# Splitting the K and Q bf16-part spills to DRAM into one store per part, with the K_out and Q_out counts rescaled

A Trainium2 kernel in raw Bass, reviewed for correctness before it was run.

## The reference

~~~python
import numpy as np
import jax
import jax.numpy as jnp
def _softmax(x, axis=-1):
    return jax.nn.softmax(x, axis=axis)
def _gelu(x):
    return jax.nn.gelu(x, approximate=True)
def _silu(x):
    return jax.nn.silu(x)
def _sigmoid(x):
    return jax.nn.sigmoid(x)
def _layernorm(x, axis=-1, eps=1e-05):
    m = jnp.mean(x, axis=axis, keepdims=True)
    v = jnp.var(x, axis=axis, keepdims=True)
    return (x - m) / jnp.sqrt(v + eps)
def _scatter_add(tgt, idx, src, axis=0):
    return tgt.at[idx].add(src)
def _segment_sum(src, seg, n):
    return jax.ops.segment_sum(src, seg, n)
kernel_name = 'mk_decoder_postln_d1_seqx_r4_14c534'
def setup_inputs(seed: int=0):
    np.random.seed(seed)
    _w = jnp.asarray
    def _rec_inputs():
        import jax
        import jax.numpy as jnp
        _rk = jax.random.key(seed)
        x = 7.22e-05 + 1 * jax.random.normal(jax.random.fold_in(_rk, 1), (4, 512, 256), jnp.float32)
        _lenS = 512 - jax.random.randint(jax.random.fold_in(_rk, 7), (4,), 0, max(1, 512 // 4) + 1, jnp.int32)
        _lenS2 = 512 - jax.random.randint(jax.random.fold_in(_rk, 8), (4,), 0, max(1, 512 // 4) + 1, jnp.int32)
        _ctx_1024P = jax.random.normal(jax.random.fold_in(_rk, 11), (4, 16, 256), jnp.float32)
        _ctx_1024c = jax.random.dirichlet(jax.random.fold_in(_rk, 511), 0.3 * jnp.ones((16,), jnp.float32), (4, 512))
        _ctx_1024t = jnp.einsum('bsk,bkd->bsd', _ctx_1024c, _ctx_1024P)
        _ctx_1024t = _ctx_1024t * jax.lax.rsqrt(jnp.mean(jnp.square(_ctx_1024t)) + 1e-12) * 0.953939
        ctx_1024 = 4.13588e-05 + 0.999923 * (_ctx_1024t + 0.3 * jax.random.normal(jax.random.fold_in(_rk, 611), (4, 512, 256), jnp.float32))
        return (x, ctx_1024)
    x, ctx_1024 = _rec_inputs()
    def _L0_attn_setup():
        import jax, jax.numpy as jnp
        from jax import lax
        import numpy as np
        D = 256
        H = 16
        DK = D // 2 // H
        DV = D // H
        GATE_NORM = 16.0
        SCALE = DK ** (-0.5)
        EPS = 1e-05
        def _split_heads(x, dh):
            B, L, _ = x.shape
            return x.reshape(B, L, H, dh).transpose(0, 2, 1, 3)
        def _gla_scan(q, k, v, log_gate):
            B = q.shape[0]
            qt = jnp.moveaxis(q, 2, 0)
            kt = jnp.moveaxis(k, 2, 0)
            vt = jnp.moveaxis(v, 2, 0)
            gt = jnp.exp(jnp.moveaxis(log_gate, 2, 0))
            def step(state, inp):
                qq, kk, vv, gg = inp
                state = state * gg[..., None] + kk[..., :, None] * vv[..., None, :]
                out = jnp.einsum('bhd,bhde->bhe', qq, state)
                return (state, out)
            init = jnp.zeros((B, H, DK, DV), dtype=q.dtype)
            _, outs = lax.scan(step, init, (qt, kt, vt, gt))
            return jnp.moveaxis(outs, 0, 2)
        key = jax.random.key(seed)
        ks = jax.random.split(key, 10)
        s = 0.02
        return {'inputs': jax.random.normal(ks[0], (4, 1024, D), dtype=jnp.float32), 'Wq': jax.random.normal(ks[1], (D, D // 2), dtype=jnp.float32) * s, 'Wk': jax.random.normal(ks[2], (D, D // 2), dtype=jnp.float32) * s, 'Wg1': jax.random.normal(ks[3], (D, 16), dtype=jnp.float32) * s, 'Wg2': jax.random.normal(ks[4], (16, D // 2), dtype=jnp.float32) * s, 'Wv': jax.random.normal(ks[5], (D, D), dtype=jnp.float32) * s, 'Wg': jax.random.normal(ks[6], (D, D), dtype=jnp.float32) * s, 'bg': jax.random.normal(ks[7], (D,), dtype=jnp.float32) * s, 'Wo': jax.random.normal(ks[8], (D, D), dtype=jnp.float32) * s}
    _L0_attn_all = _L0_attn_setup()
    _L0_attn_in = {k: v for k, v in _L0_attn_all.items() if k in ('Wq', 'Wk', 'Wg1', 'Wg2', 'Wv', 'Wg', 'bg', 'Wo')}
    del _L0_attn_all
    def _L0_xattn_setup():
        import jax, jax.numpy as jnp
        import numpy as np
        EMBED = 256
        HEADS = 16
        HEAD_DIM = EMBED // HEADS
        key = jax.random.key(seed)
        ks = jax.random.split(key, 7)
        B, Sd, Se = (4, 512, 512)
        dec = jax.random.normal(ks[0], (B, Sd, EMBED), dtype=jnp.float32)
        enc = jax.random.normal(ks[1], (B, Se, EMBED), dtype=jnp.float32)
        scale = 1.0 / np.sqrt(EMBED)
        W_q = jax.random.normal(ks[2], (EMBED, EMBED), dtype=jnp.float32) * scale
        W_k = jax.random.normal(ks[3], (EMBED, EMBED), dtype=jnp.float32) * scale
        W_v = jax.random.normal(ks[4], (EMBED, EMBED), dtype=jnp.float32) * scale
        W_o = jax.random.normal(ks[5], (EMBED, EMBED), dtype=jnp.float32) * scale
        b_o = jax.random.normal(ks[6], (EMBED,), dtype=jnp.float32) * 0.01
        return {'decoder_input': dec, 'encoder_output': enc, 'W_q': W_q, 'W_k': W_k, 'W_v': W_v, 'W_o': W_o, 'b_o': b_o}
    _L0_xattn_all = _L0_xattn_setup()
    _L0_xattn_in = {k: v for k, v in _L0_xattn_all.items() if k in ('W_q', 'W_k', 'W_v', 'W_o', 'b_o')}
    del _L0_xattn_all
    def _L0_ffn_setup():
        import jax, jax.numpy as jnp
        import numpy as np
        DIM = 256
        def _reference_tuple_inner(x, W_r, W_k, W_v, mu_r, mu_k):
            B, T, C = x.shape
            x_prev = jnp.concatenate([jnp.zeros((B, 1, C), x.dtype), x[:, :-1, :]], axis=1)
            xr = mu_r * x + (1.0 - mu_r) * x_prev
            xk = mu_k * x + (1.0 - mu_k) * x_prev
            r = jax.nn.sigmoid(jnp.einsum('btc,dc->btd', xr, W_r))
            k = jnp.einsum('btc,dc->btd', xk, W_k)
            k_act = jnp.square(jax.nn.relu(k))
            out = r * jnp.einsum('btc,dc->btd', k_act, W_v)
            new_state = x[:, -1, :]
            return (out, new_state)
        key = jax.random.key(seed)
        ks = jax.random.split(key, 6)
        B, T, C = (8, 512, DIM)
        x = jax.random.normal(ks[0], (B, T, C), dtype=jnp.float32)
        s = 1.0 / np.sqrt(C)
        W_r = jax.random.uniform(ks[1], (C, C), jnp.float32, -s, s)
        W_k = jax.random.uniform(ks[2], (C, C), jnp.float32, -s, s)
        W_v = jax.random.uniform(ks[3], (C, C), jnp.float32, -s, s)
        mu_r = jax.random.uniform(ks[4], (C,), jnp.float32)
        mu_k = jax.random.uniform(ks[5], (C,), jnp.float32)
        return {'x': x, 'W_r': W_r, 'W_k': W_k, 'W_v': W_v, 'mu_r': mu_r, 'mu_k': mu_k}
    _L0_ffn_all = _L0_ffn_setup()
    _L0_ffn_in = {k: v for k, v in _L0_ffn_all.items() if k in ('W_r', 'W_k', 'W_v', 'mu_r', 'mu_k')}
    del _L0_ffn_all
    return {'x': x, 'ctx_1024': ctx_1024, 'L0_attn_Wq': _L0_attn_in['Wq'], 'L0_attn_Wk': _L0_attn_in['Wk'], 'L0_attn_Wg1': _L0_attn_in['Wg1'], 'L0_attn_Wg2': _L0_attn_in['Wg2'], 'L0_attn_Wv': _L0_attn_in['Wv'], 'L0_attn_Wg': _L0_attn_in['Wg'], 'L0_attn_bg': _L0_attn_in['bg'], 'L0_attn_Wo': _L0_attn_in['Wo'], 'L0_xattn_W_q': _L0_xattn_in['W_q'], 'L0_xattn_W_k': _L0_xattn_in['W_k'], 'L0_xattn_W_v': _L0_xattn_in['W_v'], 'L0_xattn_W_o': _L0_xattn_in['W_o'], 'L0_xattn_b_o': _L0_xattn_in['b_o'], 'L0_ffn_W_r': _L0_ffn_in['W_r'], 'L0_ffn_W_k': _L0_ffn_in['W_k'], 'L0_ffn_W_v': _L0_ffn_in['W_v'], 'L0_ffn_mu_r': _L0_ffn_in['mu_r'], 'L0_ffn_mu_k': _L0_ffn_in['mu_k']}
def reference(x, ctx_1024, L0_attn_Wq, L0_attn_Wk, L0_attn_Wg1, L0_attn_Wg2, L0_attn_Wv, L0_attn_Wg, L0_attn_bg, L0_attn_Wo, L0_xattn_W_q, L0_xattn_W_k, L0_xattn_W_v, L0_xattn_W_o, L0_xattn_b_o, L0_ffn_W_r, L0_ffn_W_k, L0_ffn_W_v, L0_ffn_mu_r, L0_ffn_mu_k):
    import jax
    import jax.numpy as jnp
    def _L0_attn_ref(inputs, Wq, Wk, Wg1, Wg2, Wv, Wg, bg, Wo):
        import jax, jax.numpy as jnp
        from jax import lax
        import numpy as np
        D = 256
        H = 16
        DK = D // 2 // H
        DV = D // H
        GATE_NORM = 16.0
        SCALE = DK ** (-0.5)
        EPS = 1e-05
        def _split_heads(x, dh):
            B, L, _ = x.shape
            return x.reshape(B, L, H, dh).transpose(0, 2, 1, 3)
        def _gla_scan(q, k, v, log_gate):
            B = q.shape[0]
            qt = jnp.moveaxis(q, 2, 0)
            kt = jnp.moveaxis(k, 2, 0)
            vt = jnp.moveaxis(v, 2, 0)
            gt = jnp.exp(jnp.moveaxis(log_gate, 2, 0))
            def step(state, inp):
                qq, kk, vv, gg = inp
                state = state * gg[..., None] + kk[..., :, None] * vv[..., None, :]
                out = jnp.einsum('bhd,bhde->bhe', qq, state)
                return (state, out)
            init = jnp.zeros((B, H, DK, DV), dtype=q.dtype)
            _, outs = lax.scan(step, init, (qt, kt, vt, gt))
            return jnp.moveaxis(outs, 0, 2)
        B, L, _ = inputs.shape
        q = _split_heads(inputs @ Wq, DK)
        k = _split_heads(inputs @ Wk * SCALE, DK)
        kg = _split_heads(inputs @ Wg1 @ Wg2, DK)
        v = _split_heads(inputs @ Wv, DV)
        gate = jax.nn.silu(inputs @ Wg + bg)
        log_gate = jax.nn.log_sigmoid(kg) / GATE_NORM
        o = _gla_scan(q, k, v, log_gate)
        mu = jnp.mean(o, axis=-1, keepdims=True)
        var = jnp.var(o, axis=-1, keepdims=True)
        o = (o - mu) * lax.rsqrt(var + EPS)
        o = o.transpose(0, 2, 1, 3).reshape(B, L, D)
        return gate * o @ Wo
    def _L0_xattn_ref(decoder_input, encoder_output, W_q, W_k, W_v, W_o, b_o):
        import jax, jax.numpy as jnp
        import numpy as np
        EMBED = 256
        HEADS = 16
        HEAD_DIM = EMBED // HEADS
        B, Sd, E = decoder_input.shape
        Se = encoder_output.shape[1]
        Q = (decoder_input @ W_q).reshape(B, Sd, HEADS, HEAD_DIM)
        K = (encoder_output @ W_k).reshape(B, Se, HEADS, HEAD_DIM)
        V = (encoder_output @ W_v).reshape(B, Se, HEADS, HEAD_DIM)
        scores = jnp.einsum('bqhd,bkhd->bhqk', Q, K) / jnp.sqrt(jnp.float32(HEAD_DIM))
        attn = jax.nn.softmax(scores, axis=-1)
        out = jnp.einsum('bhqk,bkhd->bqhd', attn, V).reshape(B, Sd, E)
        return out @ W_o + b_o
    def _L0_ffn_ref(x, W_r, W_k, W_v, mu_r, mu_k):
        import jax, jax.numpy as jnp
        import numpy as np
        DIM = 256
        def _reference_tuple_inner(x, W_r, W_k, W_v, mu_r, mu_k):
            B, T, C = x.shape
            x_prev = jnp.concatenate([jnp.zeros((B, 1, C), x.dtype), x[:, :-1, :]], axis=1)
            xr = mu_r * x + (1.0 - mu_r) * x_prev
            xk = mu_k * x + (1.0 - mu_k) * x_prev
            r = jax.nn.sigmoid(jnp.einsum('btc,dc->btd', xr, W_r))
            k = jnp.einsum('btc,dc->btd', xk, W_k)
            k_act = jnp.square(jax.nn.relu(k))
            out = r * jnp.einsum('btc,dc->btd', k_act, W_v)
            new_state = x[:, -1, :]
            return (out, new_state)
        return _reference_tuple_inner(x, W_r, W_k, W_v, mu_r, mu_k)[0]
    x = _layernorm(x + _L0_attn_ref(x, L0_attn_Wq, L0_attn_Wk, L0_attn_Wg1, L0_attn_Wg2, L0_attn_Wv, L0_attn_Wg, L0_attn_bg, L0_attn_Wo), axis=-1)
    x = _layernorm(x + _L0_xattn_ref(x, ctx_1024, L0_xattn_W_q, L0_xattn_W_k, L0_xattn_W_v, L0_xattn_W_o, L0_xattn_b_o), axis=-1)
    x = _layernorm(x + _L0_ffn_ref(x, L0_ffn_W_r, L0_ffn_W_k, L0_ffn_W_v, L0_ffn_mu_r, L0_ffn_mu_k), axis=-1)
    return x
_drawn_inputs = setup_inputs
def setup_inputs(seed=0):
    import zlib
    import numpy as np
    out = dict(_drawn_inputs(seed))
    spreads = {}
    factors = {'L0_attn_Wg1': 59.397,
     'L0_attn_Wg2': 56.03,
     'L0_attn_bg': 8.0,
     'L0_xattn_b_o': 6.118,
     'L0_ffn_W_r': 2.796,
     'L0_ffn_mu_r': 6.584}
    for name, (base, spread) in spreads.items():
        noise = np.random.default_rng([zlib.crc32(name.encode()), seed]).standard_normal(out[name].shape)
        drawn = base * np.exp(spread * noise) if base else spread * noise
        out[name] = jnp.asarray(drawn.astype(out[name].dtype))
    for name, factor in factors.items():
        out[name] = (out[name] * factor).astype(out[name].dtype)
    return out
~~~

## The kernel before

This version passed the check below.

Parts that the change does not touch are left out, as marked.

~~~python
from contextlib import ExitStack
import concourse.bass as bass
from concourse import mybir
ALU = mybir.AluOpType
ACT = mybir.ActivationFunctionType
F32 = mybir.dt.float32
BF16 = mybir.dt.bfloat16
AX = mybir.AxisListType
P = 128
B, S, D = 4, 512, 256
H = 16
DK, DV = 8, 16
HD = 16
ND = D // P
NT = S // P
NG = H // 4
EPS = 1e-5
LAG = 5
SLOTS_K = [0, 0, 1, 1, 0, 2]
SLOTS_Q = [0, 1, 0, 1, 2, 0]
NS = 16 * len(SLOTS_K)
NR = NS + 3
STEPS = range(-2, B + 2)
def stages(s):
    return [x if 0 <= x < B else None for x in (s + 2, s + 1, s, s - 1, s - 2)]
SIDE_USES = {
    (0, 0): ("V0", "b", 2), (0, 1): ("V1", "b", 1),
# ... lines 28 to 36 left out
def scan_slot(s):
    return 5 if s == -1 else 8
def scan_bank(s, name):
    if name[0] == "o":
        return 7 if s < 0 else 0
    return 5 + int(name[2:]) % 2 if s < 0 else 2
MAXIMA = {}
for _which, _slot, _quarters, _heads in (("b", 0, 10 * NT, range(LAG, H)), ("o", 10, 5 * NT, range(LAG))):
# ... lines 45 to 48 left out
PARTS = {(2, 3): ("b", 1), (6, 2): ("b", 2), (10, 1): ("b", 3), (14, 0): ("o", 0)}
ROWS = {(3, 2): ("b", 1), (6, 3): ("b", 2), (10, 3): ("b", 3), (14, 3): ("o", 0)}
# ... lines 51 to 81 left out
USES = number_uses()
BANK = {name: use[0] for (name, _), use in USES.items()}
FIRST = 1
def count(per, b, n):
    return b * per + (n + FIRST)
def build(nc, t):
    ctx = ExitStack()
    with ctx:
        def sb(name, shape, dt=F32):
            return ctx.enter_context(nc.sbuf_tensor(name, shape, dt))
        counting = []
        def sem(name):
            counting.append(ctx.enter_context(nc.semaphore(name)))
            return counting[-1]
        banks = [ctx.enter_context(nc.psum_tensor(f"bank{i}", [P, 512], F32)) for i in range(8)]
# ... lines 97 to 132 left out
        VB = sb("VB", [3 * H, DV, S], BF16)
        kz = sb("kz", [P, 3, S])
        ab = sb("ab", [P, 3, S])
        U = sb("U", [P, 2, S])
# ... lines 137 to 144 left out
        full32 = sb("full32", [P, ND, S])
        parts = sb("parts", [P, 3, ND, S], BF16)
        cT = sb("cT", [P, ND, S])
        KS = sb("KS", [NR, H, S], BF16)
        QS = sb("QS", [NR, H, S], BF16)
        Vs = sb("Vs", [P, NT, H, 32])
        MX = sb("MX", [P, H * NT])
        MR = sb("MR", [P, 2, 16])
        MP = sb("MP", [P, 8, 16], BF16)
        mrow = sb("mrow", [48, P], BF16)
        PT = sb("PT", [P, 2, NT, S])
        den = sb("den", [P, S])
        OT = sb("OT", [P, NG, S])
# ... lines 158 to 168 left out
        w_in = ctx.enter_context(nc.semaphore("w_in"))
        w2_in = ctx.enter_context(nc.semaphore("w2_in"))
        cst = ctx.enter_context(nc.semaphore("cst"))
        ks_set = ctx.enter_context(nc.semaphore("ks_set"))
        xT_in = sem("xT_in"); xt_in = sem("xt_in"); cT_in = sem("cT_in")
        v_hi = sem("v_hi"); v_r1 = sem("v_r1"); v_mid = sem("v_mid"); v_lo = sem("v_lo")
        v_in = sem("v_in")
        kz_abs = sem("kz_abs"); kz_exp = sem("kz_exp"); kz_ln = sem("kz_ln")
        kz_ls = sem("kz_ls"); decay = sem("decay")
        z_abs = sem("z_abs"); z_exp = sem("z_exp"); z_ln = sem("z_ln"); z_ls = sem("z_ls"); z_sig = sem("z_sig")
        gate_z = sem("gate_z")
        s_done = sem("s_done"); p_done = sem("p_done"); r_done = sem("r_done")
        o_sq = sem("o_sq"); o_rs = sem("o_rs"); o_gate = sem("o_gate"); gated = sem("gated")
        st_done = [sem(f"st{n}_done") for n in range(3)]
        mv_done = [sem(f"mv{n}_done") for n in range(3)]
        ve_done = [sem(f"ve{n}_done") for n in range(3)]
        rs_done = [sem(f"rs{n}_done") for n in range(3)]
        x1_done = sem("x1_done"); x1b_done = sem("x1b_done")
        K_hi = sem("K_hi"); K_r1 = sem("K_r1"); K_mid = sem("K_mid"); K_lo = sem("K_lo"); K_out = sem("K_out")
        Q_hi = sem("Q_hi"); Q_r1 = sem("Q_r1"); Q_mid = sem("Q_mid"); Q_lo = sem("Q_lo"); Q_out = sem("Q_out")
        K_in = [sem(f"K_in{g}") for g in range(NG)]
        Q_in = [sem(f"Q_in{g}") for g in range(NG)]
        m_step = sem("m_step"); m_parts = sem("m_parts"); m_in = sem("m_in")
        pv_done = sem("pv_done"); d_sh = sem("d_sh"); d_ln = sem("d_ln"); d_inv = sem("d_inv"); normal = sem("normal")
        x2_done = sem("x2_done"); mix_p = sem("mix_p"); mix_done = sem("mix_done")
        r_abs = sem("r_abs"); r_exp = sem("r_exp"); r_ln = sem("r_ln"); r_ls = sem("r_ls"); r_sig = sem("r_sig")
        ka2 = sem("ka2"); f_mul = sem("f_mul"); x3_done = sem("x3_done"); o_out = sem("o_out")
        loads = [(wv, "wv"), (wg1, "wg1"), (wg2, "wg2"), (vsel32, "vsel"), (wq, "wq"), (wk, "wk"), (wg, "wg"),
                 (bg, "bg"), (ident, "ident"), (mur, "mur"), (muk, "muk"), (hsel, "hsel"), (mavg, "mavg")]
        loads2 = [(xwk, "xwk"), (wo, "wo"), (xwq, "xwq"), (xwv, "xwv"), (xwo, "xwo"),
                  (fwr, "fwr"), (fwk, "fwk"), (fwv, "fwv")]
        W_ALL = 16 * len(loads)
        W2_ALL = 16 * (len(loads2) + 1)
        CST = 9
        out_v = t["out"].rearrange("b (t p) d -> b p t d", p=P)
        xtok_v = t["x"].rearrange("b (t p) d -> b p t d", p=P)
        def full_of(name, b):
            bank, _, signal = USES.get((name, b), (0, 0, 0))
            return full[bank], signal + FIRST
        def free_for(name, b):
            bank, use, _ = USES[name, b]
            return free[bank], use - 1 + FIRST
        def read(name, b):
            bank, use, _ = USES[name, b]
            return free[bank], use + FIRST
        def bank_of(name, b):
            return BANK[name] if b is None else USES[name, b][0]
        def filled(name, b=None):
            return full[bank_of(name, b)]
        def emptied(name, b=None):
            return free[bank_of(name, b)]
        def bank(name, b=None):
            return banks[bank_of(name, b)]
        def tokens(name):
            return bank(name)[:, :].rearrange("p (t n) -> p t n", t=2)
        block = ctx.enter_context(nc.Block())
        @block.sync
        def _(sp):
            sp.dma_start(xT[:, :, :], t["xT"][0]).then_inc(xT_in, 16)
            for dst, name in loads:
                sp.dma_start(dst[tuple(slice(None) for _ in dst.shape)], t[name]).then_inc(w_in, 16)
            for s in counting:
                sp.sem_inc(s, FIRST)
            sp.dma_start(cT[:, :, :], t["cT"][0]).then_inc(cT_in, 16)
            for dst, name in loads2:
                sp.dma_start(dst[tuple(slice(None) for _ in dst.shape)], t[name]).then_inc(w2_in, 16)
            sp.dma_start(xbo[:, :], t["xbo"][None, :].broadcast_to([P, D])).then_inc(w2_in, 16)
            sp.dma_start(xtok[:, :, :], xtok_v[0]).then_inc(xt_in, 16)
            def keys_in(b, g):
                sp.wait_ge(ks_set, 3)
                sp.wait_ge(K_out, count(16, b, 16))
                sp.wait_ge(*full_of(f"s{4 * g + 3}.2", b - 1))
                sp.wait_ge(*full_of(f"s{4 * g + 3}.3", b - 1))
                for s, part in enumerate(SLOTS_K):
                    heads = t["k_parts"][b, part, g // 2].rearrange("(h d) n -> d h n", d=HD)
                    sp.dma_start(KS[HD * s:HD * s + HD, 4 * g:4 * g + 4, :],
                                 heads[:, 4 * (g % 2):4 * (g % 2) + 4, :]).then_inc(K_in[g], 16)
            def queries_in(b, g):
                sp.wait_ge(Q_out, count(16, b, 16))
                sp.wait_ge(*full_of(f"s{4 * g + 3}.2", b - 1))
                sp.wait_ge(*full_of(f"s{4 * g + 3}.3", b - 1))
                for s, part in enumerate(SLOTS_Q):
                    heads = t["q_parts"][b, part, g // 2].rearrange("(h d) n -> d h n", d=HD)
                    sp.dma_start(QS[HD * s:HD * s + HD, 4 * g:4 * g + 4, :],
                                 heads[:, 4 * (g % 2):4 * (g % 2) + 4, :]).then_inc(Q_in[g], 16)
            for s in STEPS:
                r, o, b, f, e = stages(s)
                if b is not None:
                    keys_in(b, NG - 1)
                    queries_in(b, NG - 1)
                if o is not None and b is not None:
                    sp.wait_ge(*full_of("V1", b))
                    sp.dma_start(cT[:, :, :], t["cT"][o]).then_inc(cT_in, 16)
                if e is not None:
                    sp.wait_ge(x3_done, count(NT, e, NT))
                    sp.dma_start(out_v[e], y3[:, :, :]).then_inc(o_out, 16)
                if r is not None:
                    sp.wait_ge(*full_of(f"vb{DV - 1}", r - 1))
                    sp.wait_ge(*full_of(f"vb{DV - 2}", r - 1))
                    for p, part in enumerate((v_hi, v_mid, v_lo)):
                        sp.wait_ge(part, count(1, r, 1))
                        for m in range(ND):
                            sp.dma_start(VB[H * p + 8 * m:H * p + 8 * m + 8, :, :], parts[:, p, m, :]).then_inc(v_in, 16)
                if o is not None:
                    sp.wait_ge(K_lo, count(1, o, 1))
                    sp.dma_start(t["k_parts"][o].rearrange("s t p n -> p s t n"), parts[:, :, :, :]).then_inc(K_out, 16)
                    keys_in(o, 0)
                    if o + 1 < B:
                        sp.wait_ge(x1_done, count(NT, o, NT))
                        sp.dma_start(xtok[:, :, :], xtok_v[o + 1]).then_inc(xt_in, 16)
                if o is not None:
                    keys_in(o, 1)
                    sp.wait_ge(Q_lo, count(1, o, 1))
                    sp.dma_start(t["q_parts"][o].rearrange("s t p n -> p s t n"), parts[:, :, :, :]).then_inc(Q_out, 16)
                    queries_in(o, 0)
                    queries_in(o, 1)
                if r is not None and r + 1 < B:
                    sp.wait_ge(*full_of("gz1", r))
                    sp.dma_start(xT[:, :, :], t["xT"][r + 1]).then_inc(xT_in, 16)
                if o is not None:
                    keys_in(o, 2)
                    queries_in(o, 2)
            sp.wait_ge(o_out, 16 * B + FIRST)
            sp.wait_ge(K_out, 16 * B + FIRST)
            sp.wait_ge(Q_out, 16 * B + FIRST)
        @block.tensor
        def _(pe):
            pe.wait_ge(w_in, W_ALL)
            pe.wait_ge(cst, CST)
            def project(out, w_of, x_of):
                for k in range(ND):
                    ins = pe.matmul(out, w_of(k), x_of(k), start=(k == 0), stop=(k == ND - 1))
                return ins
            def by_feature(name, b, w, m, x):
                pe.wait_ge(*free_for(name, b))
                project(bank(name)[:, :], lambda k: w[:, k, m * P:(m + 1) * P], lambda k: x[:, k, :]).then_inc(filled(name), 1)
            def by_token(name, b, x, w, m, tiles=ND):
                pe.wait_ge(*free_for(name, b))
                for half in range(2):
                    tt = 2 * m + half
                    for k in range(tiles):
                        ins = pe.matmul(bank(name)[:, half * D:(half + 1) * D], x[:, k, tt * P:(tt + 1) * P],
                                        w[:, k, :], start=(k == 0), stop=(k == tiles - 1))
                ins.then_inc(filled(name), 1)
            def turn(name, b, x, m):
                pe.wait_ge(*free_for(name, b))
                for tt in range(NT):
                    ins = pe.transpose(bank(name)[:, tt * P:(tt + 1) * P], x[:, tt, m * P:(m + 1) * P], ident[:, :])
                ins.then_inc(filled(name), 1)
            def broadcast_value(a, e):
                if e == 0:
                    pe.wait_ge(v_in, count(96, a, 96))
                pe.wait_ge(*free_for(f"vb{e}", a))
                pe.matmul(bank(f"vb{e}", a)[:, :], vsel[:, :], VB[:, e, :], start=True, stop=True).then_inc(filled(f"vb{e}", a), 1)
            def reduce_step(a, e):
                g, j, i = e // 8, (e % 8) // 2, e % 2
                pe.wait_ge(p_done, count(DV, a, e + 1))
                if e % 8 == 0:
                    pe.wait_ge(*free_for(f"o{g}", a))
                pe.matmul(bank(f"o{g}", a)[32 * j:32 * j + 32, :], hsel[:, i, :], Pq[:, e % 2, :],
                          start=(i == 0), stop=(i == 1)).then_inc(r_done, 1)
            def max_rows(b, g):
                pe.wait_ge(m_parts, count(NG, b, g + 1))
                pe.wait_ge(*free_for(f"mr{g}", b))
                pe.transpose(bank(f"mr{g}")[:, 0:P // 2].bitcast(BF16),
                             MP[:, :, :].rearrange("p s n -> p (s n)"), identb[:, :]).then_inc(filled(f"mr{g}"), 1)
            def max_tile(b, h, i):
                if h % 4 == 0 and i == 0:
                    pe.wait_ge(K_in[h // 4], count(96, b, 96))
                    pe.wait_ge(Q_in[h // 4], count(96, b, 96))
                n = f"m{h}.{i}"
                pe.wait_ge(*free_for(n, b))
                pe.matmul(bank(n)[:, :], QS[0:NS, h, i * P:(i + 1) * P], KS[0:NS, h, :],
                          start=True, stop=True).then_inc(filled(n), 1)
            def score_tile(b, h, i):
                if i == 0 and h % 4 == 0:
                    pe.wait_ge(m_in, count(16 * NG, b, 16 * (h // 4 + 1)))
                n = f"s{h}.{i}"
                pe.wait_ge(*free_for(n, b))
                pe.matmul(bank(n)[:, :], KS[0:NR, h, i * P:(i + 1) * P], QS[0:NR, h, :],
                          start=True, stop=True).then_inc(filled(n), 1)
            def value_tile(b, h, i):
                g, j = h // 4, h % 4
                pe.wait_ge(*read(f"s{h}.{i}", b))
                if h == 0 and i == 0:
                    pe.wait_ge(*read("V0", b))
                    pe.wait_ge(*read("V1", b))
                if j == 0 and i == 0:
                    pe.wait_ge(*free_for(f"pv{g}", b))
                ins = pe.matmul(bank(f"pv{g}")[32 * j:32 * j + 32, :], Vs[:, i, h, :], PT[:, h % 2, i, :],
# ... lines 359 to 421 left out
            def feed_forward(f, at):
                if at == (2, 0):
                    pe.wait_ge(normal, count(NG, f, NG))
                    by_token("y0", f, OT, xwo, 0, NG)
                if at == (2, 1):
                    by_token("y1", f, OT, xwo, 1, NG)
                if at == (4, 0):
                    pe.wait_ge(x2_done, count(NT, f, NT))
                    turn("t0", f, x2, 0)
                if at == (4, 1):
                    turn("t1", f, x2, 1)
                if at == (5, 3):
                    pe.wait_ge(mix_done, count(2, f, 1))
                    by_token("r0", f, xr, fwr, 0)
                if at == (6, 2):
                    by_token("r1", f, xr, fwr, 1)
                if at == (8, 1):
                    pe.wait_ge(mix_done, count(2, f, 2))
                    by_feature("f0", f, fwk, 0, xk)
                if at == (8, 3):
                    by_feature("f1", f, fwk, 1, xk)
                if at == (11, 3):
                    pe.wait_ge(ka2, count(2, f, 2))
                    by_token("w0", f, ka, fwv, 0)
                if at == (12, 3):
                    by_token("w1", f, ka, fwv, 1)
            for s in STEPS:
                r, o, b, f, e = stages(s)
                stage = {"r": r, "o": o, "b": b, "f": f, "e": e}
                for n in range(H):
                    for i in range(NT):
                        if b is not None:
                            score_tile(b, n, i)
                        if r is not None:
                            projecting(r, (n, i), n - scan_slot(s))
                        if o is not None:
                            gated_end(o, (n, i), n + H - scan_slot(s - 1))
                        if f is not None:
                            feed_forward(f, (n, i))
                        if b is not None and n == 0 and i < 2:
                            by_token(f"V{i}", b, cT, xwv, i)
                        for which, h, tile in MAXIMA.get((n, i), []):
                            if stage[which] is not None:
                                max_tile(stage[which], h, tile)
                        if (n, i) in ROWS and stage[ROWS[n, i][0]] is not None:
                            max_rows(stage[ROWS[n, i][0]], ROWS[n, i][1])
                        if n >= 1 and b is not None:
                            value_tile(b, n - 1, i)
                        if n == 0 and f is not None:
                            value_tile(f, H - 1, i)
        @block.scalar
        def _(act):
            act.preload_act_table_set("natural_log_exp_and_others")
            act.wait_ge(w_in, W_ALL)
            act.wait_ge(cst, CST)
            def projecting(r, at, slot):
                if at in ((1, 2), (1, 3)):
                    m = at[1] - 2
                    act.wait_ge(*full_of(f"gv{m}", r))
                    if m == 0:
                        act.wait_ge(Q_lo, count(1, r - 2, 1) if r >= 2 else FIRST)
                    act.activation(full32[:, m, :], bank(f"gv{m}")[:, :], ACT.Copy).then_inc(emptied(f"gv{m}"), 1)
                if at == (1, 3):
                    act.wait_ge(*read("gv0", r))
                    act.wait_ge(*read("gv1", r))
                    act.wait_ge(Q_out, count(16, r - 2, 16) if r >= 2 else FIRST)
                    act.activation(parts[:, 0, :, :], full32[:, :, :], ACT.Copy).then_inc(v_hi, 1)
                if at == (2, 0):
                    act.wait_ge(*full_of("gg1", r))
                    act.activation(kg1[:, :], bank("gg1")[0:16, :], ACT.Copy).then_inc(emptied("gg1"), 1)
                if at == (2, 3):
                    act.wait_ge(v_r1, count(1, r, 1))
                    act.activation(parts[:, 1, :, :], full32[:, :, :], ACT.Copy).then_inc(v_mid, 1)
                if at == (3, 1):
                    act.wait_ge(*full_of("gg", r))
                    act.activation(kz[:, 0, :], bank("gg")[:, :], ACT.Copy).then_inc(emptied("gg"), 1)
                if at == (3, 2):
                    act.wait_ge(*full_of("gq", r))
                    act.wait_ge(p_done, count(DV, r, 0))
                    act.activation(qT[:, :], bank("gq")[:, :], ACT.Copy).then_inc(emptied("gq"), 1)
                if at == (3, 3):
                    act.wait_ge(*full_of("gk", r))
                    act.wait_ge(s_done, count(DV, r, 0))
                    act.activation(kT[:, :], bank("gk")[:, :], ACT.Copy, scale=float(DK) ** -0.5).then_inc(emptied("gk"), 1)
                if at == (3, 3):
                    act.wait_ge(*read("gg", r))
                    act.wait_ge(s_done, count(DV, r, 0))
                    act.activation(ab[:, 0, :], kz[:, 0, :], ACT.Abs).then_inc(kz_abs, 1)
                if at == (4, 0):
                    act.wait_ge(kz_abs, count(1, r, 1))
                    act.activation(ab[:, 0, :], ab[:, 0, :], ACT.Exp, scale=-1.0).then_inc(kz_exp, 1)
                if at == (4, 1):
                    act.wait_ge(kz_exp, count(1, r, 1))
                    act.activation(ab[:, 0, :], ab[:, 0, :], ACT.Ln, bias=one[:, :]).then_inc(kz_ln, 1)
                if at == (5, 1):
                    act.wait_ge(kz_ls, count(1, r, 1))
                    act.activation(ab[:, 0, :], ab[:, 0, :], ACT.Exp, scale=1.0 / 16.0).then_inc(decay, 1)
                if at in ((10, 2), (11, 1)):
                    m = at[0] - 10
                    act.wait_ge(*full_of(f"gz{m}", r))
                    act.wait_ge(o_gate, count(1, r, 0))
                    act.activation(kz[:, 1 + m, :], bank(f"gz{m}")[:, :], ACT.Identity,
                                   bias=bg[:, m:m + 1]).then_inc(emptied(f"gz{m}"), 1)
                if at == (11, 2):
                    act.wait_ge(*read("gz0", r))
                    act.wait_ge(*read("gz1", r))
                    act.wait_ge(gated, count(1, r, 0))
                    act.activation(ab[:, 1:3, :], kz[:, 1:3, :], ACT.Abs).then_inc(z_abs, 1)
                if at == (12, 0):
                    act.wait_ge(z_abs, count(1, r, 1))
                    act.activation(ab[:, 1:3, :], ab[:, 1:3, :], ACT.Exp, scale=-1.0).then_inc(z_exp, 1)
                if at == (12, 3):
                    act.wait_ge(z_exp, count(1, r, 1))
                    act.activation(ab[:, 1:3, :], ab[:, 1:3, :], ACT.Ln, bias=one[:, :]).then_inc(z_ln, 1)
                if (slot, at[1]) == (5, 0):
                    act.wait_ge(r_done, count(DV, r, 8))
                    act.wait_ge(*full_of("gy1", r - 1))
                    act.activation(oS[:, 0, :], bank("o0", r)[:, :], ACT.Copy).then_inc(emptied("o0", r), 1)
            def gated_end(o, at):
                if at == (0, 3):
                    act.wait_ge(z_ls, count(1, o, 1))
                    act.activation(ab[:, 1:3, :], ab[:, 1:3, :], ACT.Exp).then_inc(z_sig, 1)
                if at == (0, 2):
                    act.wait_ge(r_done, count(DV, o, DV))
                    act.activation(oS[:, 1, :], bank("o1", o)[:, :], ACT.Copy).then_inc(emptied("o1", o), 1)
                if at == (2, 1):
                    act.wait_ge(*read("mean", o))
                    act.activation(sq[:, :, :], oS[:, :, :], ACT.Square).then_inc(o_sq, 1)
                if at == (3, 0):
                    act.wait_ge(*full_of("var", o))
                    act.wait_ge(gate_z, count(1, o, 1))
                    act.activation(rsd, bank("var")[:, :], ACT.Ln, bias=eps[:, :]).then_inc(emptied("var"), 1)
                    act.wait_ge(*read("var", o))
                    act.activation(rsd, rsd, ACT.Exp, scale=-0.5).then_inc(o_rs, 1)
                if at == (4, 0):
                    for m in range(ND):
                        act.wait_ge(*full_of(f"K{m}", o))
                        act.wait_ge(v_lo, count(1, min(o + 1, B - 1), 1))
                        act.activation(full32[:, m, :], bank(f"K{m}")[:, :], ACT.Copy).then_inc(emptied(f"K{m}"), 1)
                    act.wait_ge(*read("K0", o))
                    act.wait_ge(*read("K1", o))
                    act.wait_ge(v_in, count(96, min(o + 1, B - 1), 96))
                    act.wait_ge(Q_out, count(16, o, 0))
                    act.activation(parts[:, 0, :, :], full32[:, :, :], ACT.Copy).then_inc(K_hi, 1)
                if at == (5, 0):
                    act.wait_ge(K_r1, count(1, o, 1))
                    act.activation(parts[:, 1, :, :], full32[:, :, :], ACT.Copy).then_inc(K_mid, 1)
                if at == (6, 2):
                    for m in range(ND):
                        act.wait_ge(*full_of(f"gt{m}", o))
                        act.wait_ge(*full_of("Q1", o - 1))
                        act.activation(x1T[:, m, :], bank(f"gt{m}")[:, :], ACT.Copy).then_inc(emptied(f"gt{m}"), 1)
                if at == (7, 2):
                    for m in range(ND):
                        act.wait_ge(*full_of(f"Q{m}", o))
                        act.wait_ge(K_lo, count(1, o, 1))
                        act.activation(full32[:, m, :], bank(f"Q{m}")[:, :], ACT.Copy,
                                       scale=float(HD) ** -0.5).then_inc(emptied(f"Q{m}"), 1)
                    act.wait_ge(*read("Q0", o))
                    act.wait_ge(*read("Q1", o))
                    act.wait_ge(K_out, count(16, o, 16))
                    act.activation(parts[:, 0, :, :], full32[:, :, :], ACT.Copy).then_inc(Q_hi, 1)
                if at == (8, 1):
                    act.wait_ge(Q_r1, count(1, o, 1))
                    act.activation(parts[:, 1, :, :], full32[:, :, :], ACT.Copy).then_inc(Q_mid, 1)
            def feed_forward(f, at):
                if at == (4, 2):
                    for m in range(ND):
                        act.wait_ge(*full_of(f"t{m}", f))
                        act.wait_ge(mix_done, count(2, f, 0))
                        act.activation(x2T[:, m, 1:S + 1], bank(f"t{m}")[:, :], ACT.Copy).then_inc(emptied(f"t{m}"), 1)
                if at in ((6, 1), (7, 0)):
                    m = at[0] - 6
                    act.wait_ge(*full_of(f"r{m}", f))
                    act.wait_ge(o_out, count(16, f, 0))
                    act.activation(rl[:, 2 * m:2 * m + 2, :], tokens(f"r{m}"), ACT.Copy).then_inc(emptied(f"r{m}"), 1)
                if at == (8, 1):
                    act.wait_ge(*read("r1", f))
                    act.wait_ge(x3_done, count(NT, f, 0))
                    act.activation(ra[:, :, :], rl[:, :, :], ACT.Abs).then_inc(r_abs, 1)
                if at == (9, 0):
                    act.wait_ge(r_abs, count(1, f, 1))
                    act.activation(ra[:, :, :], ra[:, :, :], ACT.Exp, scale=-1.0).then_inc(r_exp, 1)
                if at == (9, 2):
                    act.wait_ge(r_exp, count(1, f, 1))
                    act.activation(ra[:, :, :], ra[:, :, :], ACT.Ln, bias=one[:, :]).then_inc(r_ln, 1)
                if at in ((8, 3), (9, 1)):
                    m = at[0] - 8
                    act.wait_ge(*full_of(f"f{m}", f))
                    act.wait_ge(*full_of("w1", f - 1))
                    act.activation(ka[:, m, :], bank(f"f{m}")[:, :], ACT.Relu).then_inc(emptied(f"f{m}"), 1)
                    act.wait_ge(*read(f"f{m}", f))
                    act.activation(ka[:, m, :], ka[:, m, :], ACT.Square).then_inc(ka2, 1)
                if at == (10, 3):
                    act.wait_ge(r_ls, count(1, f, 1))
                    act.activation(ra[:, :, :], ra[:, :, :], ACT.Exp).then_inc(r_sig, 1)
            def max_rows(b, g):
                act.wait_ge(*full_of(f"mr{g}", b))
                act.wait_ge(m_in, count(16 * NG, b, 16 * g))
                act.activation(mrow[:, :], bank(f"mr{g}")[0:48, 0:P // 2].bitcast(BF16), ACT.Copy).then_inc(emptied(f"mr{g}"), 1)
                act.wait_ge(*read(f"mr{g}", b))
                act.dma_start(QS[NS:NR, 4 * g:4 * g + 4, :], mrow[:, :]).then_inc(m_in, 16)
            def exp_tile(b, h, i):
                n = f"s{h}.{i}"
                act.wait_ge(*full_of(n, b))
                if i == 0:
                    act.wait_ge(pv_done, FIRST + max(H * b + h - 1, 0))
                act.activation(PT[:, h % 2, i, :], bank(n)[:, :], ACT.Exp).then_inc(emptied(n), 1)
            def unload(b, g):
                act.wait_ge(pv_done, count(H, b, 4 * (g + 1)))
                act.wait_ge(*full_of("y1", b - 1))
                act.activation(OT[:, g, :], bank(f"pv{g}")[:, :], ACT.Copy).then_inc(emptied(f"pv{g}"), 1)
            def invert(b, g):
                act.wait_ge(d_sh, count(NG, b, g + 1))
                act.activation(den[:, :], den[:, :], ACT.Ln).then_inc(d_ln, 1)
                act.wait_ge(d_ln, count(NG, b, g + 1))
                act.activation(den[:, :], den[:, :], ACT.Exp, scale=-1.0).then_inc(d_inv, 1)
            for s in STEPS:
                r, o, b, f, e = stages(s)
                stage = {"r": r, "o": o, "b": b, "f": f, "e": e}
                for n in range(H):
                    group = ((f, NG - 1) if n == 1 else (b, n // 4 - 1)) if n % 4 == 1 else (None, None)
                    for i in range(NT):
                        if i == 0 and group[0] is not None:
                            unload(*group)
                        if r is not None:
# ... lines 648 to 666 left out
        def _(dve):
# ... lines 668 to 680 left out
            def first_rest(hi, r1, b):
                dve.wait_ge(hi, count(1, b, 1))
                dve.tensor_tensor(full32[:, :, :], full32[:, :, :], parts[:, 0, :, :], ALU.subtract).then_inc(r1, 1)
            def second_rest(mid, lo, b):
                dve.wait_ge(mid, count(1, b, 1))
                dve.tensor_tensor(parts[:, 2, :, :], full32[:, :, :], parts[:, 1, :, :], ALU.subtract).then_inc(lo, 1)
            def statistics(n, src, b):
                for tt in range(NT):
# ... lines 689 to 699 left out
            def projecting(r, at, slot):
# ... lines 701 to 709 left out
                if 0 <= slot < DV // 2:
                    e = 2 * slot + i // 2
                    if i % 2 == 0:
# ... lines 713 to 715 left out
                        dve.tensor_tensor(U[:, e % 2, :], kT[:, :], bank(f"vb{e}", r)[:, :], ALU.mult).then_inc(emptied(f"vb{e}", r), 1)
                    else:
                        dve.wait_ge(*read(f"vb{e}", r))
                        if e == 1 or e == 0:
# ... lines 720 to 723 left out
            def gated_end(o, at):
                if at == (4, 1):
                    first_rest(K_hi, K_r1, o)
                if at == (7, 3):
                    first_rest(Q_hi, Q_r1, o)
                if at == (8, 2):
                    second_rest(Q_mid, Q_lo, o)
                if at == (0, 1):
                    dve.wait_ge(z_ln, count(1, o, 1))
# ... lines 733 to 797 left out
            def max_tile(b, h, i):
                n = f"m{h}.{i}"
                dve.wait_ge(*full_of(n, b))
                if h % 4 == 0 and i == 0:
                    dve.wait_ge(m_parts, count(NG, b - 1, h // 4 + 1) if b else FIRST)
                dve.tensor_reduce(MX[:, NT * h + i:NT * h + i + 1], bank(n)[:, :], AX.X, ALU.max).then_inc(emptied(n), 1)
            def spread(b, g):
# ... lines 805 to 810 left out
            for s in STEPS:
                r, o, b, f, e = stages(s)
                stage = {"r": r, "o": o, "b": b, "f": f, "e": e}
                for n in range(H):
                    group = ((f, NG - 1) if n == 1 else (b, n // 4 - 1)) if n % 4 == 1 else (None, None)
                    for i in range(NT):
                        if e is not None:
# ... lines 818 to 832 left out
        def _(pool):
# ... lines 834 to 836 left out
            def second_rest(mid, lo, b):
                pool.wait_ge(mid, count(1, b, 1))
                pool.tensor_tensor(parts[:, 2, :, :], full32[:, :, :], parts[:, 1, :, :], ALU.subtract).then_inc(lo, 1)
            def inverse_deviation(n, b):
                pool.wait_ge(mv_done[n], count(1, b, 1))
# ... lines 842 to 853 left out
            def gated_end(o, at):
# ... lines 855 to 866 left out
                if at == (5, 0):
                    second_rest(K_mid, K_lo, o)
                if at == (5, 1):
                    inverse_deviation(0, o)
                if at == (6, 3):
                    pool.wait_ge(w2_in, W2_ALL)
                    pool.wait_ge(x1_done, count(NT, o, NT))
                    pool.wait_ge(x2_done, count(NT, o - 1, 0) if o else FIRST)
                    pool.tensor_tensor(x1b[:, o % 2, :, :], x1[:, :, :], xbo[:, :].unsqueeze(1).broadcast_to([P, NT, D]),
                                       ALU.add).then_inc(x1b_done, 1)
# ... lines 877 to 884 left out
            def max_parts(b, g):
                pool.wait_ge(*read(f"m{4 * g + 3}.{NT - 2}", b))
                pool.wait_ge(*read(f"m{4 * g + 3}.{NT - 1}", b))
                pool.wait_ge(*full_of(f"mr{(g - 1) % NG}", b if g else b - 1))
                m = MX[:, 16 * g:16 * g + 16]
                ops = [lambda: pool.tensor_tensor(MP[:, 0, :], m, zero[:, :], ALU.add),
                       lambda: pool.tensor_tensor(MR[:, 0, :], m, MP[:, 0, :], ALU.subtract),
                       lambda: pool.tensor_tensor(MP[:, 1, :], MR[:, 0, :], zero[:, :], ALU.add)]
                for k, op in enumerate(ops):
                    op().then_inc(m_step, 1)
                    pool.wait_ge(m_step, count(3 * NG, b, 3 * g + k + 1))
# ... lines 896 to 943 left out
def kernel(**inputs):
# ... lines 945 to 949 left out
    for name, a in layouts({k: np.asarray(v) for k, v in inputs.items()}).items():
        arrays[f"in_{name}"] = np.ascontiguousarray(a)
        t[name] = nc.dram_tensor(f"in_{name}", a.shape, mybir.dt.from_np(a.dtype), kind="ExternalInput").ap()
    for name in ("k_parts", "q_parts"):
        t[name] = nc.dram_tensor(name, (B, 3, ND, P, S), BF16, kind="Internal").ap()
    t["out"] = nc.dram_tensor("out_0", (B, S, D), F32, kind="ExternalOutput").ap()
# ... lines 956 to 959 left out
~~~

## The change

The kernel keeps K and Q as three bf16 parts (high, middle, low) in `parts` and spills them to DRAM so that they can be reloaded in the slot layout of `KS` and `QS`. Previously one store moved all three parts once the low part was ready. Now each part is stored as soon as its own semaphore (`K_hi`, `K_mid`, `K_lo`, and likewise for Q) signals, so the first two stores overlap the computation of the remaining parts. `K_out` and `Q_out` therefore rise by 48 per batch instead of 16, and the waits on them are rescaled to match.

~~~diff
--- before.py
+++ after.py
@@ -235,17 +235,17 @@
             sp.dma_start(xbo[:, :], t["xbo"][None, :].broadcast_to([P, D])).then_inc(w2_in, 16)
             sp.dma_start(xtok[:, :, :], xtok_v[0]).then_inc(xt_in, 16)
             def keys_in(b, g):
                 sp.wait_ge(ks_set, 3)
-                sp.wait_ge(K_out, count(16, b, 16))
+                sp.wait_ge(K_out, count(48, b, 48))
                 sp.wait_ge(*full_of(f"s{4 * g + 3}.2", b - 1))
                 sp.wait_ge(*full_of(f"s{4 * g + 3}.3", b - 1))
                 for s, part in enumerate(SLOTS_K):
                     heads = t["k_parts"][b, part, g // 2].rearrange("(h d) n -> d h n", d=HD)
                     sp.dma_start(KS[HD * s:HD * s + HD, 4 * g:4 * g + 4, :],
                                  heads[:, 4 * (g % 2):4 * (g % 2) + 4, :]).then_inc(K_in[g], 16)
             def queries_in(b, g):
-                sp.wait_ge(Q_out, count(16, b, 16))
+                sp.wait_ge(Q_out, count(48, b, 48))
                 sp.wait_ge(*full_of(f"s{4 * g + 3}.2", b - 1))
                 sp.wait_ge(*full_of(f"s{4 * g + 3}.3", b - 1))
                 for s, part in enumerate(SLOTS_Q):
                     heads = t["q_parts"][b, part, g // 2].rearrange("(h d) n -> d h n", d=HD)
@@ -269,18 +269,20 @@
                         sp.wait_ge(part, count(1, r, 1))
                         for m in range(ND):
                             sp.dma_start(VB[H * p + 8 * m:H * p + 8 * m + 8, :, :], parts[:, p, m, :]).then_inc(v_in, 16)
                 if o is not None:
-                    sp.wait_ge(K_lo, count(1, o, 1))
-                    sp.dma_start(t["k_parts"][o].rearrange("s t p n -> p s t n"), parts[:, :, :, :]).then_inc(K_out, 16)
+                    for p, part in enumerate((K_hi, K_mid, K_lo)):
+                        sp.wait_ge(part, count(1, o, 1))
+                        sp.dma_start(t["k_parts"][o, p].rearrange("t p n -> p t n"), parts[:, p, :, :]).then_inc(K_out, 16)
                     keys_in(o, 0)
                     if o + 1 < B:
                         sp.wait_ge(x1_done, count(NT, o, NT))
                         sp.dma_start(xtok[:, :, :], xtok_v[o + 1]).then_inc(xt_in, 16)
                 if o is not None:
                     keys_in(o, 1)
-                    sp.wait_ge(Q_lo, count(1, o, 1))
-                    sp.dma_start(t["q_parts"][o].rearrange("s t p n -> p s t n"), parts[:, :, :, :]).then_inc(Q_out, 16)
+                    for p, part in enumerate((Q_hi, Q_mid, Q_lo)):
+                        sp.wait_ge(part, count(1, o, 1))
+                        sp.dma_start(t["q_parts"][o, p].rearrange("t p n -> p t n"), parts[:, p, :, :]).then_inc(Q_out, 16)
                     queries_in(o, 0)
                     queries_in(o, 1)
                 if r is not None and r + 1 < B:
                     sp.wait_ge(*full_of("gz1", r))
@@ -288,10 +290,10 @@
                 if o is not None:
                     keys_in(o, 2)
                     queries_in(o, 2)
             sp.wait_ge(o_out, 16 * B + FIRST)
-            sp.wait_ge(K_out, 16 * B + FIRST)
-            sp.wait_ge(Q_out, 16 * B + FIRST)
+            sp.wait_ge(K_out, 48 * B + FIRST)
+            sp.wait_ge(Q_out, 48 * B + FIRST)
         @block.tensor
         def _(pe):
             pe.wait_ge(w_in, W_ALL)
             pe.wait_ge(cst, CST)
@@ -483,9 +485,9 @@
                     act.activation(full32[:, m, :], bank(f"gv{m}")[:, :], ACT.Copy).then_inc(emptied(f"gv{m}"), 1)
                 if at == (1, 3):
                     act.wait_ge(*read("gv0", r))
                     act.wait_ge(*read("gv1", r))
-                    act.wait_ge(Q_out, count(16, r - 2, 16) if r >= 2 else FIRST)
+                    act.wait_ge(Q_out, count(48, r - 2, 48) if r >= 2 else FIRST)
                     act.activation(parts[:, 0, :, :], full32[:, :, :], ACT.Copy).then_inc(v_hi, 1)
                 if at == (2, 0):
                     act.wait_ge(*full_of("gg1", r))
                     act.activation(kg1[:, :], bank("gg1")[0:16, :], ACT.Copy).then_inc(emptied("gg1"), 1)
@@ -560,9 +562,9 @@
                         act.activation(full32[:, m, :], bank(f"K{m}")[:, :], ACT.Copy).then_inc(emptied(f"K{m}"), 1)
                     act.wait_ge(*read("K0", o))
                     act.wait_ge(*read("K1", o))
                     act.wait_ge(v_in, count(96, min(o + 1, B - 1), 96))
-                    act.wait_ge(Q_out, count(16, o, 0))
+                    act.wait_ge(Q_out, count(48, o, 0))
                     act.activation(parts[:, 0, :, :], full32[:, :, :], ACT.Copy).then_inc(K_hi, 1)
                 if at == (5, 0):
                     act.wait_ge(K_r1, count(1, o, 1))
                     act.activation(parts[:, 1, :, :], full32[:, :, :], ACT.Copy).then_inc(K_mid, 1)
@@ -578,9 +580,9 @@
                         act.activation(full32[:, m, :], bank(f"Q{m}")[:, :], ACT.Copy,
                                        scale=float(HD) ** -0.5).then_inc(emptied(f"Q{m}"), 1)
                     act.wait_ge(*read("Q0", o))
                     act.wait_ge(*read("Q1", o))
-                    act.wait_ge(K_out, count(16, o, 16))
+                    act.wait_ge(K_out, count(48, o, 48))
                     act.activation(parts[:, 0, :, :], full32[:, :, :], ACT.Copy).then_inc(Q_hi, 1)
                 if at == (8, 1):
                     act.wait_ge(Q_r1, count(1, o, 1))
                     act.activation(parts[:, 1, :, :], full32[:, :, :], ACT.Copy).then_inc(Q_mid, 1)
~~~

## The check

The check is the build for the chip, then a run in the instruction-level simulator with its race detector on. The run must end, and the outputs must be finite and agree with the reference within bounds. The ways it can end:

A. it passes
B. a data race: two accesses to the same memory (SBUF, PSUM or DRAM) that nothing orders, a PSUM bank conflict among them
C. a semaphore race: a wait that different increments can meet, or an increment or clear that is not ordered with a wait and can change what the wait sees
D. deadlock or hang: instructions wait on each other for ever, whether the build finds the cycle, the simulator stops, or the run times out
E. NaN or inf turns up in an output or on the way
F. wrong values: finite, but they differ from the reference by more than the check allows
G. a read of memory that was never written or still holds another tile's data, or an access out of bounds
H. the build refuses the kernel: no space, an operand or instruction that the hardware rules do not allow, or a check of the builder such as low-precision accumulation
I. the chip stops the program with an error

## The review, before the run

**Counts of K_out and Q_out.** Each batch now issues three stores of 16, so the value after batch b is 48b + 49, with `FIRST` = 1.
- `count(48, b, 48)` gives 48b + 49. This form is used in `keys_in`, `queries_in`, the `Q_hi` guard, and the `v_hi` guard with b = r − 2.
- `count(48, o, 0)` gives 48o + 1, which is everything through batch o − 1.
- The final waits are 48·4 + 1 = 193, equal to the total.
- Every visible use of the two semaphores has been converted. A forgotten 16-based wait would pass early, but none is visible.

**Can a partial sum satisfy a wait?** Three stores may be in flight on one semaphore. No wait uses an intermediate value such as 48b + 17, so a wait for 48b + 49 needs all three complete. The Trainium skill's page on DMA warns about a later transfer's early increments filling an earlier wait. Here batch o+1's first K store needs `K_hi`(o+1). ACT signals that only after `Q_out` reaches 48(o+1) + 1, and SP issues those Q stores after passing its K_out waits in `keys_in(o, 0)` and `keys_in(o, 1)`. Batch o+1's Q stores need `Q_hi`(o+1), which follows ACT's own earlier waits on `Q_out` in program order. `v_in` and `K_in` already use several transfers per wait in the passing version.

**New SP waits on hi and mid.** SP waits `count(1, o, 1)` = o + 2 on `K_hi`, then `K_mid`, then `K_lo`. The next increments of `K_hi` and `K_mid` lie behind `Q_out` of batch o, which SP issues after these waits. The next `Q_hi` and `Q_mid` lie behind `K_out` of batch o+1, again later in SP. No wait can confuse two trips.

**Reuse of `parts`, the place deserving least trust.** Stores of parts 0 and 1 now run while later parts are still being made.
- `parts[:, 0]` is stored after `K_hi`. DVE's `first_rest` only reads it. The next writer is `Q_hi`, behind `act.wait_ge(K_out, count(48, o, 48))`.
- `parts[:, 1]` is stored after `K_mid`. Pool's `second_rest` only reads it. The next writer is `Q_mid`, later on ACT and so behind the same wait.
- `parts[:, 2]` is stored after `K_lo`. The next writer is DVE for `Q_lo`, which waits `Q_mid` and inherits the order.
- After the Q stores, `v_hi`(r) waits for all 48 of batch r − 2, and `v_mid` and `v_lo` chain from it. Where K follows V in a step, `K_hi` still waits `v_in` for the VB loads.
- While part 0 is being stored, ACT writes part 1, a disjoint free range. The VB loads already do this with `v_hi`, `v_mid`, `v_lo`.

**`full32`.** No DMA reads it, and its guards (`K_lo`, `Q_lo`, `v_lo`) are unchanged.

**DRAM order.** The three stores write disjoint `[o, p]` blocks. Every reload follows SP's wait for all 48, in this step and for group 3 in the next step.

**First and last trips.** For r = 0 and 1, `v_hi` waits only for `FIRST`, and no Q store precedes it. At s = 2, r is None and o = 3: `K_hi` waits `Q_out` ≥ 145, which batches 0 to 2 supply.

**Deadlock.** SP's waits sit where the `K_lo` and `Q_lo` waits sat. The added ones are already implied by those, so no new cycle of waits arises.

**Shapes.** `t["k_parts"][o, p]` is (2, 128, 512). The rearrange `t p n -> p t n` gives [128, 2, 512], matching `parts[:, p, :, :]`. Both are bf16, with contiguous 1 KiB runs. The Python `p` does not affect the pattern letter.

**Numerics.** The same bytes reach the same DRAM addresses.

Chances: A 93%, B 2.5%, C 2%, D 1%, E 0.2%, F 0.5%, G 0.3%, H 0.4%, I 0.1%.

Forecast: A

## The result

The version passed the check.

## Which parts matter

Each of these was run through the same check:

- the change without its part at lines 273 to 282 (from `sp.wait_ge(K_lo, count(1, o, 1))`) of the kernel before: deadlocked ("DeadlockException: Deadlock detected! / simulate(): machine quiescent with 26 timeline(s) still parked — deadlock: /   core 0 I-200: parked on SemWait { wait: SyncWait { sync_type: semaphore, id: 164, ant_name: Some("K_out"), wait_mode: sem_ge_imm, wait_value: Some(49), wait_reg: None }, receive_overhead_ns: 0 }")
- the change without its part at lines 292 to 293 (from `sp.wait_ge(K_out, 16 * B + FIRST)`) of the kernel before: passed the check
- the change without its part at lines 564 to 582 (from `act.wait_ge(Q_out, count(16, o, 0))`) of the kernel before: failed with a semaphore race ("SemaphoreRace: Activation (I-3209) waits for semaphore $164 K_out >= 17, which can be met by SP (I-196) (incremented it to 17) and also by SP (I-200) (incremented it to 49): on hardware the wait may pass after either.")

## Why

**Complete sums, not partial ones.** Each batch adds three stores of 16 to `K_out`, from `FIRST` = 1. After batch b the value is 48b + 49. The waits ask for exactly that: `sp.wait_ge(K_out, count(48, b, 48))` in `keys_in` and `act.wait_ge(K_out, count(48, o, 48))` before `Q_hi`. For batch 0 the wait is for 49, which needs every increment of all three stores.

The run with the ACT guards before `K_hi` and `Q_hi` left at 16 shows what a partial sum does. The guard before `Q_hi` of batch 0 then waits for 17, and the tool reports it "can be met by SP (I-196) (incremented it to 17) and also by SP (I-200) (incremented it to 49)". Such a wait does not say which of the stores have landed. It guards `parts[:, 0, :, :]`, which the activation for `Q_hi` overwrites and which the first K store reads. The tool stopped at the semaphore race, so whether a data race on `parts` would also be reported is not shown.

**No later batch fills an earlier wait.** The first K store of batch o+1 needs `K_hi` of o+1. ACT gives that only after `act.wait_ge(Q_out, count(48, o, 0))`, taken for o+1, which is 48o + 49 and so needs all Q stores of batch o. SP issues those after its `K_out` waits in `keys_in(o, 0)` and `keys_in(o, 1)`. On ACT, the `K_out` wait before `Q_hi` of batch o also stands ahead of `K_hi` of o+1.

**Early stores against later writers.** The first two stores now run while `parts` is still being filled. ACT writes `parts[:, 1, :, :]` while part 0 is read, a disjoint range. DVE and Pool only read parts 0 and 1 when forming the rests. Part 0 is next written at `Q_hi`, behind the full `K_out`. Part 1 follows at `Q_mid` and part 2 at `Q_lo`, chained through `Q_r1` and `Q_mid`. On the other side, `v_hi` of batch r waits for all Q stores of r − 2, and `K_hi` waits for those of the batch before.

**Waits and stores must change together.** With the two store sites left as single stores and the waits at 48, the run deadlocked on `K_out` at 49. In SP's program the single K store of batch 0 stands first and brings the value to 17. `keys_in(o, 0)` stands next and waits for 49. The next K store stands a step later in the same program, so SP waits for an increment behind itself. ACT's guard before `Q_hi` of batch 0 waits for the same 49, and the message does not name the parked engine. Either way nothing can supply it.

**The final waits do no work here.** With `16 * B + FIRST` = 65 in place of 193, the run still passed. SP has already waited for 193 on both semaphores in `keys_in` and `queries_in` of the last batch, before the end.

**Not settled.** Leaving out only the rescaled waits in `keys_in` and `queries_in`, or only the one before `v_hi`, was not run. By the counts, the `v_hi` guard for r = 2 would ask for 17 instead of 49, again a partial sum. Whether ACT's earlier waits already imply the full sum there, as SP's do for the final waits, is not shown.

## On a chip

The pass says nothing about whether three stores of 256 KiB per batch, for each of K and Q, are faster than one of 768 KiB: the skill's DMA page gives each transfer a roughly fixed cost of about 2 µs, and no timing is shown. The correctness of waiting only for the full sum also rests on that page, which says an intermediate count does not tell which bytes have landed. No run on a chip is shown.

## The review in hindsight

The forecast was right. The deciding step was "No wait uses an intermediate value such as 48b + 17, so a wait for 48b + 49 needs all three complete", followed by the argument that the next batch's first store lies behind waits on the full sum. The run with the ACT guards before `K_hi` and `Q_hi` left at 16 shows what such an intermediate value does, with the very number 17.

The review also named the reuse of `parts` as the place of least trust. That is the memory guarded by the wait that raced when left unscaled.

One point could have been sharper. The review checked that the final waits equal the total and said a forgotten 16-based wait "would pass early". It did not ask what the final waits still guard. SP's own `keys_in` and `queries_in` of the last batch already wait for 193, so a lower count there cannot let SP pass early, and the run with 65 passed.

## What to carry to other kernels

When one DMA is split into several on the same semaphore, recompute every wait and make each ask for the complete sum of its batch. A wait left at the old count can be a partial sum that different stores can meet, and a wait raised beyond what the stores ahead of it supply deadlocks. Then show that the next batch's first transfer cannot be issued before a wait for the full sum of the earlier batch has passed. Find which waits actually guard a reuse, since one already implied by an earlier wait of the same engine can hold too low a number and still pass the check.
